# A change to a kernel

A Trainium2 kernel in raw Bass. Each change is traced through the code before it is run; then its result is given, and at the end why.

## The inputs

The reference program's inputs, by name, type and shape:

~~~text
x: float32 [16, 1024, 128]
adj: int32 [16, 1024, 1024]
L0_gnn_kernel_1: float32 [128, 256]
L0_gnn_bias_1: float32 [256]
L0_gnn_gamma_1: float32 [256]
L0_gnn_beta_1: float32 [256]
L0_gnn_kernel_2: float32 [256, 128]
L0_gnn_bias_2: float32 [128]
L0_gnn_gamma_2: float32 [128]
L0_gnn_beta_2: float32 [128]
L1_gnn_W: float32 [128, 128]
L1_gnn_a: float32 [256]
L2_gnn_a_0: float32 [128, 1]
L2_gnn_a_1: float32 [128, 1]
L2_gnn_a_2: float32 [128, 1]
L2_gnn_a_3: float32 [128, 1]
L3_gnn_W: float32 [128, 128]
L3_gnn_a: float32 [256, 1]
~~~

## The kernel

This version passes the check below. Parts that the changes do not touch are left out, as marked.

~~~python
import numpy as np
import concourse.bass as bass
from concourse import mybir
from contextlib import ExitStack
def gnn_stack_kernel(nc, x_in, adj, k1, b1, g1, be1, k2, b2, g2, be2,
                     w_l1, a_l1, a2_0, a2_1, a2_2, a2_3, w_l3, a_l3, out):
    fp32, i32 = mybir.dt.float32, mybir.dt.int32
    fp16, bf16, u8 = mybir.dt.float16, mybir.dt.bfloat16, mybir.dt.uint8
    fp8 = mybir.dt.float8e4
    EDGE, EDGE_VALUE, EDGES = 8, 2.0 ** -6, 0x08080808
    ALU = mybir.AluOpType
    ACT = mybir.ActivationFunctionType
    AXX = mybir.AxisListType.X
    P = 128
    B, N, D = x_in.shape
    T = N // P
# ... lines 17 to 21 left out
    LN_EPS, BN_EPS, SLOPE = 1e-5, 1e-3, 0.2
# ... lines 23 to 30 left out
    with ctx:
# ... lines 32 to 63 left out
        ps = ctx.enter_context(nc.psum_tensor("ps", [P, 8, HALF], fp32))
# ... lines 65 to 116 left out
        RSCALE = 1024.0
        ROW_MAX = 6e4
        X0W = 2 * P + 1
        GW = P + 1
# ... lines 121 to 123 left out
        with ExitStack() as a_ctx:
# ... lines 125 to 146 left out
            with nc.Block() as block:
# ... lines 148 to 226 left out
                def _(act):
                    def normed(b, t0, t1):
                        if t0 == 0:
                            act.wait_ge(a_shift, b + 1)
                        for t in range(t0, t1):
                            last = nc.scalar.activation(xa[:, t, :], xa[:, t, :], ACT.Relu, bias=sf_a[:, t:t + 1], scale=rs_a[:, t:t + 1])
                        if t1 == T:
                            last.then_inc(a_norm, 1)
# ... lines 235 to 315 left out
        with ExitStack() as m_ctx:
# ... lines 317 to 323 left out
            with nc.Block() as block:
# ... lines 325 to 329 left out
                def _(pe):
                    pe.wait_ge(m_eg, 1)
                    nc.tensor.transpose(ps[0:1, 0, 0:P], eg[:, P:GW], ident[:, :]).then_inc(m_row_made, 1)
# ... lines 333 to 349 left out
                def _(dve):
# ... lines 351 to 354 left out
                    nc.vector.tensor_tensor(cov[:, :], eg[:, 0:P], ps[:, 1, 0:P], ALU.subtract).then_inc(m_cov, 1)
# ... lines 356 to 358 left out
                    nc.vector.tensor_scalar(var_1[:, :], ps[:, 3, 0:O2], 0.0, BN_EPS, ALU.max, ALU.add).then_inc(m_var, 1)
# ... lines 360 to 382 left out
        with ExitStack() as b_ctx:
# ... lines 384 to 397 left out
            with nc.Block() as block:
# ... lines 399 to 420 left out
                def _(dve):
                    def graph(b, par, fresh):
# ... lines 423 to 438 left out
                        nc.vector.tensor_tensor(row_lo[:, par, :, :], row[:, :, :], row_hi[:, par, :, :], ALU.subtract).then_inc(b_lo, 1)
                    def stats(b, par):
                        dve.wait_ge(b_pT, b + 1)
                        for c in range(CH):
                            last = nc.vector.bn_stats(stats_2[:, bass.ds(b * CH + c, 1), :].rearrange("p a s -> p (a s)"),
                                                      pT_b[:, par, c * HALF:(c + 1) * HALF])
                        last.then_inc(b_stats, 1)
# ... lines 446 to 454 left out
                def _(act):
# ... lines 456 to 460 left out
                    def people(b, par, k, fresh):
# ... lines 462 to 465 left out
                        nc.scalar.activation(pT_b[:, par, :], psP[par], ACT.Identity, bias=b2_sb[:, 0:1],
                                             scale=1.0 / (RSCALE * EDGE_VALUE)).then_inc(b_pT, 1)
# ... lines 468 to 480 left out
                def _(pe):
                    def rows(b, par, k, fresh):
                        pe.wait_ge(b_whT_in[par], (k + 1) * 16)
                        if not fresh:
                            pe.wait_ge(b_row, b)
                        for t in range(T):
                            last = nc.tensor.matmul(psR[:, t * P:t * P + P], whT_b[:, par, t * P:t * P + P], k12[:, :],
                                                    start=True, stop=True)
                        last.then_inc(b_row_made, 1)
# ... lines 490 to 543 left out
        STEEP = 2.0 ** 64
        TINY = 1e-37
        PW = P + 1
        XW = 2 * PW
        MR = 4
        PAIRS = T // 2
        with ExitStack() as c_ctx:
            def sbc(name, shape, dt=fp32):
                return sb(name, shape, dt, c_ctx)
            def csem(name):
                return stage_sem(name)
            cases = ("A", "C")
# ... lines 556 to 560 left out
            wts = sbc("wts", [P, T, N])
            ring = {x: sbc(f"ring_{x}", [P, MR, N], u8) for x in cases}
            ring_int = {x: ring[x][:, :, :].bitcast(i32) for x in cases}
            off = sbc("off", [P, T, N], u8)
            off_int, off_fp8 = off[:, :, :].bitcast(i32), off[:, :, :].bitcast(fp8)
            lk = sbc("lk", [P, 2, N])
            xA, xB = ([sbc(f"{n}{k}", [P, T, P]) for k in range(2)] for n in ("xA", "xB"))
            xC = [sbc(f"xC{k}", [P, T, P]) for k in range(3)]
            qT = sbc("qT", [P, N])
            hN, hT = sbc("hN", [P, T, P]), sbc("hT_c", [P, N])
# ... lines 571 to 577 stand in the diff
            quo = sbc("quo", [P, T, PW])
# ... lines 579 to 585 stand in the diff
            te, us = sbc("te", [P, T]), sbc("us", [P, T])
            arg = sbc("arg", [P, 4, T])
            steep_t = {x: sbc(f"steep_t_{x}", [P, T]) for x in cases}
            ex = {x: sbc(f"ex_{x}", [P, 4, T]) for x in cases}
            rec = sbc("rec", [P, T])
            recB = sbc("recB", [P, T])
            v2 = sbc("v2", [P, 2, 2])
# ... lines 593 to 597 left out
            mv_2, sc_2, sh_2, vr_2, rs_2 = sbc("mv_2", [P, 2]), sbc("sc_2", [P, 1]), sbc("sh_2", [P, 1]), sbc("vr_2", [P, 1]), sbc("rs_2", [P, 1])
            log_x = sbc("log_x", [P, 1])
            S = {}
            for x in cases:
                for n in ("var", "rstd", "shift", "h", "hT_made", "hT", "s_made", "s_row", "peak", "top_made", "top", "cols_made",
                          "cols", "steep", "args", "exp", "ind", "wh_made", "prod", "hi", "fac", "below", "mask", "tile", "up", "agg",
                          "done"):
                    S[x, n] = csem(f"{x}_{n}")
                S[x, "ring"] = [csem(f"{x}_ring{k}") for k in range(2)]
            for n in ("q_in", "q", "qT_made", "x1"):
# ... lines 608 to 614 stand in the diff
            S["C", "out"] = [csem(f"C_out{k}") for k in range(3)]
            (c_var, c_rstd, c_arow_made, c_atop, c_atop_made, c_norms, c_wok) = (csem(n) for n in (
                "c_var", "c_rstd", "c_arow_made", "c_atop", "c_atop_made", "c_norms", "c_wok"))
            def half(bank):
                return ps[:, bank:bank + 2, :]
            P_SLOTS = [half(4).rearrange("p a b -> p (a b)"), half(6).rearrange("p a b -> p (a b)")]
            Q_SLOTS = [half(0), half(2)]
# ... lines 622 to 631 stand in the diff
                    pool.wait_ge(c_var, 1)
                    pool.tensor_tensor(rs_2[:, :], vr_2[:, :], mhalf[:, 0:1], ALU.pow).then_inc(c_rstd, 1)
                @block.tensor
# ... lines 635 to 641 left out
                def _(dve):
                    nc.vector.bn_aggr(mv_2[:, :], stats_2[:, :, :].rearrange("p n s -> p (n s)"))
                    dve.drain()
                    nc.vector.tensor_scalar(vr_2[:, :], mv_2[:, 1:2], BN_EPS, None, ALU.add).then_inc(c_var, 1)
# ... lines 646 to 649 left out
                    nc.vector.tensor_reduce(wsum[:, 0:1], wsq[:, :], AXX, ALU.add)
                    dve.drain()
                    nc.vector.tensor_tensor(wsq[:, :], w3T[:, :], w3T[:, :], ALU.mult)
                    dve.drain()
# ... lines 654 to 660 stand in the diff
                    dve.wait_ge(c_atop_made, 1)
                    nc.vector.tensor_copy(bound_B[:, :], ps[:, 1, 0:1])
                    dve.drain()
# ... lines 664 to 666 left out
                    nc.vector.tensor_tensor(sc_2[:, :], rs_2[:, :], g2_sb[:, :], ALU.mult)
# ... lines 668 to 683 left out
            with nc.Block() as block:
                @block.sync
                def _(sp):
                    def load_mask(x, b, p):
                        if b * PAIRS + p >= 2:
                            sp.wait_ge(S[x, "mask"], b * PAIRS + p - 1)
                        sp.dma_start(ring[x][:, 2 * (p % 2):2 * (p % 2) + 2, :], maskT_dram[b, :, 2 * p:2 * p + 2, :]) \
                            .then_inc(S[x, "ring"][p % 2], 16)
                    def load_off(b, h):
                        if b > 0:
                            sp.wait_ge(S["B", "gram"], (b - 1) * T + 4 * h + 4)
                        sp.dma_start(off[:, 4 * h:4 * h + 4, :], maskT_dram[b, :, 4 * h:4 * h + 4, :]).then_inc(S["B", "ring"][h], 16)
                    def load_q(b):
                        if b > 0:
                            sp.wait_ge(S["A", "qT_made"], b)
                        sp.dma_start(qT[:, :], pTf_dram[b]).then_inc(S["A", "q_in"], 16)
                    def load_x(b):
                        if b > 1:
                            sp.wait_ge(S["A", "done"], b - 1)
                        sp.dma_start(xA[b % 2][:, :, :], x_v[b]).then_inc(S["A", "x_in"][b % 2], 16)
                    def save(b):
                        sp.wait_ge(S["C", "done"], b + 1)
                        sp.dma_start(out_v[b], xC[b % 3][:, :, :]).then_inc(S["C", "out"][b % 3], 16)
# ... lines 707 to 740 left out
                def _(pool):
                    def rstd(x, b):
                        pool.wait_ge(S[x, "var"], b + 1)
                        pool.tensor_tensor(rs_c[x][:, :], rs_c[x][:, :], mhalf[:, :], ALU.pow).then_inc(S[x, "rstd"], 1)
                    for i in range(-1, B + 1):
                        if i + 1 < B:
                            rstd("A", i + 1)
                        if 0 <= i < B:
                            rstd("B", i)
                        if 0 <= i - 1:
# ... lines 751 to 758 stand in the diff
                        for t in range(T):
                            nc.vector.bn_aggr(mv_c[x][:, t, :], st_c[x][:, t, :])
                        dve.drain()
                        nc.vector.tensor_scalar(rs_c[x][:, :], mv_c[x][:, :, 1], LN_EPS, None, ALU.add).then_inc(S[x, "var"], 1)
                    def shifts(x, b):
# ... lines 764 to 776 stand in the diff
                        dve.drain()
                        nc.vector.reduce_max(peak[x][:, :], cols[x][:, :, 0], AXX).then_inc(S[x, "peak"], 1)
                        nc.vector.tensor_scalar(steep_t[x][:, :], cols[x][:, :, 0], STEEP, None, ALU.mult).then_inc(S[x, "steep"], 1)
                    def exponents(x, b):
                        dve.wait_ge(S[x, "top_made"], b + 1)
                        nc.vector.reduce_max(top[:, :], TOPS[x], AXX).then_inc(S[x, "top"], 1)
# ... lines 783 to 787 left out
                        nc.vector.tensor_scalar(arg[:, 1, :], te[:, :], SLOPE, LOG_X, ALU.mult, ALU.add)
                        nc.vector.tensor_scalar(arg[:, 2, :], us[:, :], 0.0, None, ALU.min)
                        nc.vector.tensor_scalar(arg[:, 3, :], us[:, :], -1.0, 0.0, ALU.mult, ALU.min).then_inc(S[x, "args"], 1)
                    def factors(x, b):
                        dve.wait_ge(S[x, "exp"], b + 1)
                        dve.wait_ge(S[x, "wh_made"], b + 1)
                        wh = VALUES[x].rearrange("p (t d) -> p t d", t=T)
# ... lines 795 to 802 stand in the diff
                                                ALU.subtract).then_inc(S[x, "fac"], 1)
                    def make_below(x, b, p):
                        dve.wait_ge(S[x, "ring"][p % 2], (b * (PAIRS // 2) + p // 2 + 1) * 16)
                        dve.wait_ge(S[x, "ind"], b * T + 2 * p + 2)
                        nc.vector.scalar_tensor_tensor(m_int[x][:, 1, 2 * p:2 * p + 2, :], m_int[x][:, 1, 2 * p:2 * p + 2, :], 4,
                                                       ring_int[x][:, 2 * (p % 2):2 * (p % 2) + 2, :],
                                                       ALU.logical_shift_right, ALU.bitwise_and).then_inc(S[x, "below"], 1)
                    def make_above(x, b, p):
                        dve.wait_ge(S[x, "below"], b * PAIRS + p + 1)
                        nc.vector.tensor_tensor(m_int[x][:, 0, 2 * p:2 * p + 2, :], ring_int[x][:, 2 * (p % 2):2 * (p % 2) + 2, :],
                                                m_int[x][:, 1, 2 * p:2 * p + 2, :], ALU.bitwise_xor).then_inc(S[x, "mask"], 1)
                    def gather(x, b, c):
                        dve.wait_ge(S[x, "up"], b * T + c + 1)
                        nc.vector.scalar_tensor_tensor(agg[:, c, :], Q_SLOTS[c % 2][:, 1, 0:XW], ex[x][:, 3, c:c + 1], up_part[:, c % 2, :],
                                                       ALU.mult, ALU.add).then_inc(S[x, "agg"], 1)
# ... lines 818 to 826 left out
                    def complement(b, h):
                        dve.wait_ge(S["B", "ring"][h], (b + 1) * 16)
                        nc.vector.tensor_scalar(off_int[:, 4 * h:4 * h + 4, :], off_int[:, 4 * h:4 * h + 4, :], EDGES, None,
                                                ALU.bitwise_xor).then_inc(S["B", "off"], 1)
                    def weights(b, j):
                        dve.wait_ge(S["B", "exps"], b * T + j + 1)
                        nc.vector.scalar_tensor_tensor(wts[:, j, :], lk[:, j % 2, :], 1.0, wts[:, j, :], ALU.max,
                                                       ALU.mult).then_inc(S["B", "wts"], 1)
                    def averages(b, m):
                        dve.wait_ge(S["B", "tile"], b * T + 2 * m + 2)
                        r = recB[:, 2 * m:2 * m + 2]
                        nc.vector.tensor_scalar(r.unsqueeze(2), Q_SLOTS[m % 2][:, :, P:PW], TINY, None, ALU.max)
                        dve.drain()
                        nc.vector.reciprocal(r, r)
                        dve.drain()
                        for c in (2 * m, 2 * m + 1):
# ... lines 843 to 851 stand in the diff
                        AA, GW, CA, nextA, post = 0 <= i < B, 1 <= i <= B, 2 <= i <= B + 1, i + 1 < B, 3 <= i <= B + 2
                        old = neg = None
                        if post:
# ... lines 855 to 867 stand in the diff
                            dve.drain()
                            nc.vector.scalar_tensor_tensor(old[:, :, :], quo[:, :, 0:P], 0.0, old[:, :, :], ALU.max, ALU.add)
                        if GW:
                            weights(i - 1, 3)
# ... lines 872 to 920 stand in the diff
                                last = nc.vector.scalar_tensor_tensor(xB[i % 2][:, c, :], quo[:, c, 0:P], rec[:, c:c + 1],
                                                                      xA[i % 2][:, c, :], ALU.mult, ALU.add)
                            last.then_inc(S["A", "done"], 1)
                        if GW:
                            if i > 3:
                                dve.wait_ge(S["C", "out"][(i - 1) % 3], (i - 1) // 3 * 16)
# ... lines 927 to 945 stand in the diff
                        if nextA:
                            exponents("A", i + 1)
# ... lines 948 to 980 stand in the diff
                def _(act):
                    def up(x, b, c, before):
                        act.wait_ge(S[x, "tile"], b * T + c + 1)
                        if c >= 2:
                            act.wait_ge(S[x, "agg"], b * T + c - 1)
# ... lines 986 to 997 stand in the diff
                            act.wait_ge(S[other, "wh_made"], used)
                        nc.scalar.activation(hT[:, :], TURNS[x], ACT.Relu).then_inc(S[x, "hT"], 1)
                    def keep_s(b):
                        act.wait_ge(S["C", "s_made"], b + 1)
                        if b > 0:
                            act.wait_ge(S["C", "ind"], b * T)
                        nc.scalar.copy(s_row[:, :], S_ROWS["C"]).then_inc(S["C", "s_row"], 1)
                    def indicate(x, b, j):
                        if j == 0:
                            if b > 0:
                                act.wait_ge(S[x, "tile"], b * T)
                            act.wait_ge(S[x, "steep"], b + 1)
                            if x == "C":
                                act.wait_ge(S["C", "s_row"], b + 1)
                            else:
                                act.wait_ge(S["A", "s_made"], b + 1)
                        src = s_row[:, :] if x == "C" else S_ROWS["A"]
                        nc.scalar.activation(m_fp8[x][:, 1, j, :], src, ACT.Identity, bias=steep_t[x][:, j:j + 1],
                                             scale=STEEP, saturate=False).then_inc(S[x, "ind"], 1)
                    def exps(x, b):
                        act.wait_ge(S[x, "args"], b + 1)
                        if b > 0:
                            act.wait_ge(S[x, "agg"], b * T)
                        nc.scalar.activation(ex[x][:, :, :], arg[:, :, :], ACT.Exp).then_inc(S[x, "exp"], 1)
                    def high(x, b, k):
                        act.wait_ge(S[x, "prod"], 2 * b + k + 1)
                        nc.scalar.copy(fac[x][:, k, :, 0:PW], prod[:, k, :, :]).then_inc(S[x, "hi"], 1)
                    def score_exps(b, j):
                        act.wait_ge(S["B", "gram"], b * T + j + 1)
                        if j == 0 and b > 0:
                            act.wait_ge(S["B", "tile"], b * T)
                        if j == 0 and b > 2:
                            act.wait_ge(S["C", "done"], b - 2)
                        if b * T + j >= 2:
                            act.wait_ge(S["B", "wts"], b * T + j - 1)
                        nc.scalar.activation(lk[:, j % 2, :], P_SLOTS[j % 2], ACT.Exp, scale=1.0 - SLOPE)
                        nc.scalar.activation(wts[:, j, :], P_SLOTS[j % 2], ACT.Exp, bias=shiftB[:, 0:1],
                                             scale=SLOPE).then_inc(S["B", "exps"], 1)
                    def run(i):
                        AA, GW, CA, nextA, post = 0 <= i < B, 1 <= i <= B, 2 <= i <= B + 1, i + 1 < B, 3 <= i <= B + 2
                        for j in range(T):
# ... lines 1039 to 1087 stand in the diff
                def _(pe):
                    free_p, free_q = [None, None], [None, None]
                    def take(free, slot, used, count):
# ... lines 1091 to 1093 left out
                    def attend(x, b, c):
# ... lines 1095 to 1097 left out
                        for k in range(2):
                            for j in range(T):
                                if c == 0 and k == 0 and j % 2 == 0:
                                    pe.wait_ge(S[x, "mask"], b * PAIRS + j // 2 + 1)
# ... lines 1102 to 1110 left out
                    def turn_h(x, b, src, free, slot, used):
                        take(free, slot, S[x, used], b + 1)
                        pe.wait_ge(S[x, "h"], b + 1)
                        for t in range(T):
                            last = nc.tensor.transpose(TURNS[x][:, t * P:t * P + P], src[:, t, 0:P], ident[:, :])
                        last.then_inc(S[x, "hT_made"], 1)
                    def columns(x, b, free, slot):
                        take(free, slot, S[x, "cols"], b + 1)
                        pe.wait_ge(S[x, "hT"], b + 1)
                        for t in range(T):
                            last = nc.tensor.matmul(COLS[x][:, 2 * t:2 * t + 2], hT[:, t * P:t * P + P], v2[:, cases.index(x), :],
                                                    start=True, stop=True)
                        last.then_inc(S[x, "cols_made"], 1)
                    def rows(x, b, free, slot, used, count):
                        take(free, slot, used, count)
                        pe.wait_ge(S[x, "cols"], b + 1)
                        for t in range(T):
                            last = nc.tensor.transpose(S_ROWS[x][:, t * P:t * P + P], cols[x][:, t, 1:2].to_broadcast([P, P]), ident[:, :])
                        last.then_inc(S[x, "s_made"], 1)
                    def highest(x, b, free, slot):
                        take(free, slot, S[x, "top"], b + 1)
                        pe.wait_ge(S[x, "peak"], b + 1)
                        nc.tensor.transpose(TOPS[x], peak[x][:, 0:1].to_broadcast([P, P]), ident[:, :]).then_inc(S[x, "top_made"], 1)
                    def values(x, b, free, slot):
                        take(free, slot, S[x, "prod"], 2 * b + 2)
                        for t in range(T):
                            last = nc.tensor.matmul(VALUES[x][:, t * P:t * P + P], hT[:, t * P:t * P + P], w_use[:, cases.index(x), :],
                                                    start=True, stop=True)
                        last.then_inc(S[x, "wh_made"], 1)
                    def gram(b, j):
                        take(free_p, j % 2, S["B", "exps"], b * T + j + 1)
                        if j == 0:
                            pe.wait_ge(S["B", "lo"], b + 1)
                        if j % 4 == 0:
                            pe.wait_ge(S["B", "off"], 2 * b + j // 4 + 1)
                        for c in range(CH):
# ... lines 1147 to 1149 left out
                            nc.tensor.matmul(P_SLOTS[j % 2][:, cs], ag_hi[:, js], g_lo[:, cs], start=False, stop=False)
                            nc.tensor.matmul(P_SLOTS[j % 2][:, cs], ag_lo[:, js], g_hi[:, cs], start=False, stop=False)
                            last = nc.tensor.matmul(P_SLOTS[j % 2][:, cs], pen_id[:, :], off_fp8[:, j, cs], start=False, stop=True)
                        last.then_inc(S["B", "gram"], 1)
                    def weigh(b, c):
                        if c % 2 == 0:
                            take(free_q, c // 2 % 2, S["B", "done"], b * (T // 2) + c // 2 + 1)
# ... lines 1157 to 1163 stand in the diff
                        AA, GW, CA, nextA = 0 <= i < B, 1 <= i <= B, 2 <= i <= B + 1, i + 1 < B
                        for j in range(T):
# ... lines 1166 to 1203 stand in the diff
        limit = sb("limit", [P, 6])
        fine = sb("fine", [P, 1])
        apart = sb("apart", [P, NT])
# ... lines 1207 to 1267 left out
        def any_norm_dve(dve, count):
# ... lines 1269 to 1274 left out
            nc.vector.tensor_scalar(lrs[:, :], lmv[:, :, 1], LN_EPS, None, ALU.add).then_inc(var_ready, 1)
# ... lines 1276 to 1381 left out
        with nc.Block() as block:
# ... lines 1383 to 1404 left out
            def _(dve):
                with dve.If(dve.value_load(redo[0:1, 0:1]) != 0):
# ... lines 1407 to 1409 left out
                    nc.vector.tensor_scalar(rs1[:, :], mv1[:, :, 1], BN_EPS, None, ALU.add).then_inc(var1, 1)
# ... lines 1411 to 1468 left out
        with nc.Block() as block:
# ... lines 1470 to 1496 left out
            def norm_dve(dve, count):
# ... lines 1498 to 1503 left out
                nc.vector.tensor_scalar(lrs[:, :], lmv[:, :, 1], LN_EPS, None, ALU.add).then_inc(var3, 1)
# ... lines 1505 to 1511 left out
            def _(dve):
                with dve.If(dve.value_load(redo[0:1, 0:1]) != 0):
                    nc.vector.bn_aggr(mv2[:, 0, :], stats2[:, :, :].rearrange("p n s -> p (n s)"))
                    dve.drain()
                    nc.vector.tensor_scalar(rs2[:, :], mv2[:, :, 1], BN_EPS, None, ALU.add).then_inc(var2, 1)
# ... lines 1517 to 1687 left out
~~~

## The check

Each version is built for the chip and then run in the instruction-level simulator with its race detector on. The run must end, and the outputs must be finite and agree with the reference within bounds. A version can fail by a data race, a semaphore race, a deadlock, NaN or inf, wrong values, a read of memory that it has not written, or a refusal by the build. The simulator fills memory that was never written with NaN and refuses most reads of bytes that still belong to an earlier tile.

## Change 1, to the kernel above

~~~diff
--- before.py
+++ after.py
@@ -571,7 +571,7 @@
             s_row = sbc("s_row", [P, N])
             fac = {x: sbc(f"fac_{x}", [P, 2, T, XW], fp16) for x in cases}
             prod = sbc("prod", [P, 2, T, PW])
-            hV = sbc("hV", [P, T, PW])
+            hV = [sbc(f"hV{k}", [P, T, PW]) for k in range(2)]
             g_hi, g_lo, ag_hi, ag_lo = (sbc(n, [P, N], fp16) for n in ("g_hi", "g_lo", "ag_hi", "ag_lo"))
             up_part = sbc("up_part", [P, 2, XW])
             agg = sbc("agg", [P, T, XW])
@@ -579,7 +579,7 @@
             st_c = {x: sbc(f"st_{x}", [P, T, 6]) for x in "ABC"}
             mv_c = {x: sbc(f"mv_{x}", [P, T, 2]) for x in "ABC"}
             rs_c = {x: sbc(f"rs_{x}", [P, T]) for x in "ABC"}
-            sf_c = {x: sbc(f"sf_{x}", [P, T]) for x in cases}
+            sf_c = {x: sbc(f"sf_{x}", [P, T]) for x in "ABC"}
             top = sbc("top", [P, 1])
             cols = {x: sbc(f"cols_{x}", [P, T, 2]) for x in cases}
             peak = {x: sbc(f"peak_{x}", [P, 1]) for x in cases}
@@ -608,7 +608,7 @@
                 S["A", n] = csem(f"A_{n}")
             for n in ("neg", "neg_exp"):
                 S["C", n] = csem(f"C_{n}")
-            for n in ("var", "rstd", "h", "hT_made", "ahi", "lo", "off", "gram", "exps", "wts", "tile", "done"):
+            for n in ("var", "rstd", "shift", "h", "hT_made", "ahi", "lo", "off", "gram", "exps", "wts", "tile", "done"):
                 S["B", n] = csem(f"B_{n}")
             S["B", "ring"] = [csem(f"B_ring{k}") for k in range(2)]
             S["A", "x_in"] = [csem(f"A_x_in{k}") for k in range(2)]
@@ -622,10 +622,10 @@
             Q_FLAT = [q.rearrange("p a b -> p (a b)") for q in Q_SLOTS]
             TURN_Q, TURN_B = P_SLOTS[0], P_SLOTS[0]
             TURNS = {"A": P_SLOTS[1], "B": TURN_B, "C": Q_FLAT[0]}
-            COLS = {"A": ps[:, 4, 0:2 * T], "C": ps[:, 2, 0:2 * T]}
-            TOPS = {"A": ps[:, 5, 0:P], "C": ps[:, 3, 0:P]}
-            S_ROWS = {"A": P_SLOTS[1], "C": Q_FLAT[0]}
-            VALUES = {"A": P_SLOTS[0], "C": Q_FLAT[1]}
+            COLS = {"A": ps[:, 6, 0:2 * T], "C": ps[:, 2, 0:2 * T]}
+            TOPS = {"A": ps[:, 7, 0:P], "C": ps[:, 3, 0:P]}
+            S_ROWS = {"A": P_SLOTS[1], "C": Q_FLAT[1]}
+            VALUES = {"A": P_SLOTS[0], "C": Q_FLAT[0]}
             with nc.Block() as block:
                 @block.gpsimd
                 def _(pool):
@@ -654,7 +654,8 @@
                     nc.vector.tensor_reduce(wsum[:, 1:2], wsq[:, :], AXX, ALU.add)
                     nc.vector.tensor_scalar(pen_id[:, :], ident[:, :], -PEN / EDGE_VALUE, None, ALU.mult)
                     nc.vector.memset(log_x[:, :], LOG_X)
-                    nc.vector.memset(hV[:, :, :], 1.0)
+                    for k in range(2):
+                        nc.vector.memset(hV[k][:, :, :], 1.0)
                     nc.vector.memset(rec_top[:, :, :], 0.0)
                     for k, m in enumerate((1, 0, 3, 2)):
                         nc.vector.tensor_copy(v2[:, k // 2, k % 2:k % 2 + 1], v_rep[:, m, 0:1])
@@ -751,8 +752,8 @@
                             rstd("C", i - 1)
                 @block.vector
                 def _(dve):
-                    def stats(x, src):
-                        for t in range(T):
+                    def stats(x, src, h):
+                        for t in range(h * T // 2, (h + 1) * T // 2):
                             nc.vector.bn_stats(st_c[x][:, t, :], src[:, t, :])
                     def moments(x):
                         dve.drain()
@@ -764,13 +765,6 @@
                         dve.wait_ge(S[x, "rstd"], b + 1)
                         nc.vector.scalar_tensor_tensor(sf_c[x][:, :], mv_c[x][:, :, 0], -1.0, rs_c[x][:, :], ALU.mult,
                                                        ALU.mult).then_inc(S[x, "shift"], 1)
-                    def normed_B(b):
-                        dve.wait_ge(S["B", "rstd"], b + 1)
-                        for t in range(T):
-                            nc.vector.tensor_scalar(hV[:, t, 0:P], xB[b % 2][:, t, :], mv_c["B"][:, t, 0:1], rs_c["B"][:, t:t + 1],
-                                                    ALU.subtract, ALU.mult)
-                        dve.drain()
-                        nc.vector.tensor_scalar(hV[:, :, 0:P], hV[:, :, 0:P], 0.0, None, ALU.max).then_inc(S["B", "h"], 1)
                     def columns(x, b):
                         dve.wait_ge(S[x, "cols_made"], b + 1)
                         nc.vector.tensor_copy(cols[x][:, :, :].rearrange("p t k -> p (t k)"), COLS[x]).then_inc(S[x, "cols"], 1)
@@ -795,8 +789,8 @@
                         for k in range(2):
                             e = ex[x][:, k, :].unsqueeze(2)
                             nc.vector.tensor_copy(prod[:, k, :, P:PW], e)
-                            last = nc.vector.tensor_tensor(prod[:, k, :, 0:P], wh, e.to_broadcast([P, T, P]), ALU.mult)
-                            last.then_inc(S[x, "prod"], 1)
+                            nc.vector.tensor_tensor(prod[:, k, :, 0:P], wh, e.to_broadcast([P, T, P]), ALU.mult) \
+                                .then_inc(S[x, "prod"], 1)
                     def low(x, b, k):
                         dve.wait_ge(S[x, "hi"], 2 * b + k + 1)
                         nc.vector.tensor_tensor(fac[x][:, k, :, PW:XW], prod[:, k, :, :], fac[x][:, k, :, 0:PW],
@@ -843,9 +837,10 @@
                             last = nc.vector.scalar_tensor_tensor(xC[b % 3][:, c, :], Q_SLOTS[m % 2][:, c % 2, 0:P], recB[:, c:c + 1],
                                                                   xB[b % 2][:, c, :], ALU.mult, ALU.add)
                         last.then_inc(S["B", "done"], 1)
-                    def split_B(b):
+                    def split_g(b):
                         dve.wait_ge(S["B", "ahi"], b + 1)
                         nc.vector.tensor_tensor(g_lo[:, :], TURN_B, g_hi[:, :], ALU.subtract)
+                    def split_ag(b):
                         nc.vector.scalar_tensor_tensor(ag_lo[:, :], TURN_B, a2_use[:, 0:1], ag_hi[:, :], ALU.mult,
                                                        ALU.subtract).then_inc(S["B", "lo"], 1)
                     def run(i):
@@ -855,13 +850,16 @@
                             old, neg = xC[(i - 3) % 3], lk[:, 0, :].rearrange("p (t d) -> p t d", t=T)
                         if post:
                             quotients(2)
-                            for c in range(T):
-                                nc.vector.tensor_scalar(quo[:, c, 0:P], quo[:, c, 0:P], rec[:, c:c + 1], None, ALU.mult)
+                            nc.vector.tensor_tensor(quo[:, :, 0:P], quo[:, :, 0:P], rec[:, :].unsqueeze(2).to_broadcast([P, T, P]),
+                                                    ALU.mult)
                         if GW:
                             weights(i - 1, 0)
                             weights(i - 1, 1)
                         if CA:
                             columns("C", i - 2)
+                        if nextA:
+                            dve.wait_ge(S["A", "q_in"], (i + 2) * 16)
+                            nc.vector.tensor_scalar(qT[:, :], qT[:, :], sc_2[:, 0:1], sh_2[:, 0:1], ALU.mult, ALU.add).then_inc(S["A", "q"], 1)
                         if GW:
                             weights(i - 1, 2)
                         if post:
@@ -872,49 +870,42 @@
                         if CA:
                             exponents("C", i - 2)
                         if GW:
-                            for j in range(4, T):
-                                weights(i - 1, j)
-                        if nextA:
-                            dve.wait_ge(S["A", "q_in"], (i + 2) * 16)
-                            nc.vector.tensor_scalar(qT[:, :], qT[:, :], sc_2[:, 0:1], sh_2[:, 0:1], ALU.mult, ALU.add).then_inc(S["A", "q"], 1)
+                            weights(i - 1, 4)
+                            weights(i - 1, 5)
                         if CA:
                             factors("C", i - 2)
+                        if GW:
+                            weights(i - 1, 6)
+                            weights(i - 1, 7)
                         if post:
                             dve.drain()
                             nc.vector.tensor_scalar(neg, quo[:, :, 0:P], 0.0, None, ALU.min).then_inc(S["C", "neg"], 1)
                         for c in range(T):
                             if AA:
                                 gather("A", i, c)
-                            if c == 1 and nextA:
+                            if c == 0 and nextA:
                                 dve.wait_ge(S["A", "x_in"][(i + 1) % 2], ((i + 1) // 2 + 1) * 16)
                                 dve.wait_ge(S["A", "qT_made"], i + 2)
                                 nc.vector.tensor_tensor(xA[(i + 1) % 2][:, :, :], xA[(i + 1) % 2][:, :, :],
                                                         TURN_Q.rearrange("p (t d) -> p t d", t=T), ALU.add).then_inc(S["A", "x1"], 1)
+                            if c == 1 and nextA:
+                                dve.drain()
+                                stats("A", xA[(i + 1) % 2], 0)
                             if c == 2 and nextA:
-                                dve.drain()
-                                stats("A", xA[(i + 1) % 2])
-                            if c == 3:
-                                if nextA:
-                                    moments("A")
-                                if CA:
-                                    make_below("C", i - 2, 0)
-                            if c == 4:
-                                if CA:
-                                    make_above("C", i - 2, 0)
-                                    low("C", i - 2, 0)
+                                stats("A", xA[(i + 1) % 2], 1)
+                            if c == 3 and nextA:
+                                moments("A")
+                            if c == 4 and CA:
+                                low("C", i - 2, 0)
+                            if c == 5:
                                 if nextA:
                                     shifts("A", i + 1)
-                            if c == 5 and CA:
-                                low("C", i - 2, 1)
-                            if c == 6:
                                 if CA:
-                                    make_below("C", i - 2, 1)
-                                if post:
-                                    dve.wait_ge(S["C", "neg_exp"], i - 2)
-                                    nc.vector.scalar_tensor_tensor(old[:, :, :], neg, -1.0, old[:, :, :], ALU.add,
-                                                                   ALU.add).then_inc(S["C", "done"], 1)
+                                    low("C", i - 2, 1)
+                            if c == 6 and CA:
+                                make_below("C", i - 2, 0)
                             if c == 7 and CA:
-                                make_above("C", i - 2, 1)
+                                make_above("C", i - 2, 0)
                         if AA:
                             quotients(0)
                             for c in range(T):
@@ -927,19 +918,27 @@
                             averages(i - 1, 0)
                         if AA:
                             dve.drain()
-                            stats("B", xB[i % 2])
+                            stats("B", xB[i % 2], 0)
+                            stats("B", xB[i % 2], 1)
+                            moments("B")
+                        if CA:
+                            make_below("C", i - 2, 1)
+                            make_above("C", i - 2, 1)
+                        if GW:
+                            averages(i - 1, 1)
+                        if AA:
+                            shifts("B", i)
+                        if post:
+                            dve.wait_ge(S["C", "neg_exp"], i - 2)
+                            nc.vector.scalar_tensor_tensor(old[:, :, :], neg, -1.0, old[:, :, :], ALU.add,
+                                                           ALU.add).then_inc(S["C", "done"], 1)
                         if CA:
                             make_below("C", i - 2, 2)
-                        if AA:
-                            moments("B")
-                        if GW:
-                            averages(i - 1, 1)
-                        if CA:
                             make_above("C", i - 2, 2)
-                            make_below("C", i - 2, 3)
                         if nextA:
                             columns("A", i + 1)
                         if CA:
+                            make_below("C", i - 2, 3)
                             make_above("C", i - 2, 3)
                         if GW:
                             averages(i - 1, 2)
@@ -948,33 +947,42 @@
                         if AA:
                             complement(i, 0)
                             complement(i, 1)
+                        if nextA:
+                            factors("A", i + 1)
                         if GW:
                             averages(i - 1, 3)
                             nc.vector.tensor_tensor(rec_top[:, 1, :], rec_top[:, 1, :], recB[:, :], ALU.max)
-                        if nextA:
-                            factors("A", i + 1)
-                        if AA:
-                            normed_B(i)
-                        if GW:
-                            dve.drain()
-                            stats("C", xC[(i - 1) % 3])
-                            moments("C")
                         for c in range(T):
                             if CA:
                                 gather("C", i - 2, c)
-                            if nextA:
-                                if c < 2:
-                                    low("A", i + 1, c)
-                                if c >= 1 and c % 2 == 1:
-                                    make_below("A", i + 1, c // 2)
-                                if c >= 2 and c % 2 == 0:
-                                    make_above("A", i + 1, c // 2 - 1)
-                            if c == 2 and GW:
-                                shifts("C", i - 1)
+                            if c == 0 and GW:
+                                dve.drain()
+                                stats("C", xC[(i - 1) % 3], 0)
+                            if c == 1 and GW:
+                                stats("C", xC[(i - 1) % 3], 1)
+                            if c == 2:
+                                if GW:
+                                    moments("C")
+                                if nextA:
+                                    make_below("A", i + 1, 0)
+                            if c == 3 and nextA:
+                                make_above("A", i + 1, 0)
+                                make_below("A", i + 1, 1)
+                            if c == 4 and nextA:
+                                make_above("A", i + 1, 1)
+                                low("A", i + 1, 0)
+                            if c == 5:
+                                if GW:
+                                    shifts("C", i - 1)
+                                if AA:
+                                    split_g(i)
                             if c == 6 and AA:
-                                split_B(i)
-                        if nextA:
-                            make_above("A", i + 1, PAIRS - 1)
+                                split_ag(i)
+                            if c == 7 and nextA:
+                                low("A", i + 1, 1)
+                                for p in (2, 3):
+                                    make_below("A", i + 1, p)
+                                    make_above("A", i + 1, p)
                     for i in range(-1, B + 3):
                         run(i)
                 @block.scalar
@@ -986,12 +994,20 @@
                         elif before:
                             act.wait_ge(S[before[0], "agg"], before[1] * T + T - 1 + c)
                         nc.scalar.mul(up_part[:, c % 2, :], Q_SLOTS[c % 2][:, 0, 0:XW], ex[x][:, 2, c:c + 1]).then_inc(S[x, "up"], 1)
-                    def normed(x, b, src):
-                        act.wait_ge(S[x, "shift"], b + 1)
-                        for t in range(T):
-                            last = nc.scalar.activation(hN[:, t, :], src[:, t, :], ACT.Identity, bias=sf_c[x][:, t:t + 1],
-                                                        scale=rs_c[x][:, t:t + 1])
-                        last.then_inc(S[x, "h"], 1)
+                    def normed(x, b, src, h):
+                        if h == 0:
+                            act.wait_ge(S[x, "shift"], b + 1)
+                        if h == 0 and x == "B" and b > 1:
+                            act.wait_ge(S["B", "tile"], (b - 1) * T)
+                        for t in range(h * T // 2, (h + 1) * T // 2):
+                            if x == "B":
+                                last = nc.scalar.activation(hV[b % 2][:, t, 0:P], src[:, t, :], ACT.Relu, bias=sf_c[x][:, t:t + 1],
+                                                            scale=rs_c[x][:, t:t + 1])
+                            else:
+                                last = nc.scalar.activation(hN[:, t, :], src[:, t, :], ACT.Identity, bias=sf_c[x][:, t:t + 1],
+                                                            scale=rs_c[x][:, t:t + 1])
+                        if h == 1:
+                            last.then_inc(S[x, "h"], 1)
                     def relu_hT(x, b, other, used):
                         act.wait_ge(S[x, "hT_made"], b + 1)
                         if used > 0:
@@ -1039,49 +1055,54 @@
                             if GW:
                                 score_exps(i - 1, j)
                             if CA:
-                                if j == 0:
+                                if j == 1:
                                     relu_hT("C", i - 2, "A", min(i + 1, B))
-                                if j == 2:
-                                    keep_s(i - 2)
                                 if j == 4:
                                     exps("C", i - 2)
+                                if j == 5:
+                                    keep_s(i - 2)
                         for c in range(T):
                             if AA:
                                 up("A", i, c, ("C", i - 3) if i >= 3 else ("A", i - 1) if i >= 1 else None)
                             if CA:
-                                if c < 4:
-                                    indicate("C", i - 2, c)
+                                if c < 2:
+                                    high("C", i - 2, c)
                                 elif c < 6:
-                                    high("C", i - 2, c - 4)
-                                else:
                                     indicate("C", i - 2, c - 2)
-                            if c == 4 and post:
-                                act.wait_ge(S["C", "neg"], i - 2)
-                                nc.scalar.activation(lk[:, 0, :], lk[:, 0, :], ACT.Exp).then_inc(S["C", "neg_exp"], 1)
-                        if nextA:
-                            normed("A", i + 1, xA[(i + 1) % 2])
+                            if c >= 6 and nextA:
+                                normed("A", i + 1, xA[(i + 1) % 2], c - 6)
+                        if post:
+                            act.wait_ge(S["C", "neg"], i - 2)
+                            nc.scalar.activation(lk[:, 0, :], lk[:, 0, :], ACT.Exp).then_inc(S["C", "neg_exp"], 1)
                         if CA:
-                            indicate("C", i - 2, 6)
-                            indicate("C", i - 2, 7)
+                            indicate("C", i - 2, 4)
                         if nextA:
                             relu_hT("A", i + 1, "C", min(i - 1, B))
+                        if CA:
+                            for j in (5, 6, 7):
+                                indicate("C", i - 2, j)
+                        if AA:
+                            normed("B", i, xB[i % 2], 0)
+                            normed("B", i, xB[i % 2], 1)
+                        if nextA:
+                            exps("A", i + 1)
                             indicate("A", i + 1, 0)
-                            exps("A", i + 1)
-                            for j in range(1, 4):
-                                indicate("A", i + 1, j)
                             high("A", i + 1, 0)
+                            indicate("A", i + 1, 1)
                             high("A", i + 1, 1)
+                            indicate("A", i + 1, 2)
+                            indicate("A", i + 1, 3)
                         for c in range(T):
                             if CA:
                                 up("C", i - 2, c, ("A", i) if AA else ("C", i - 3))
                             if c < 4 and nextA:
                                 indicate("A", i + 1, c + 4)
-                            if c == 5 and AA:
+                            if c == 4 and AA:
                                 act.wait_ge(S["B", "hT_made"], i + 1)
                                 nc.scalar.copy(g_hi[:, :], TURN_B)
                                 nc.scalar.mul(ag_hi[:, :], TURN_B, a2_use[:, 0:1]).then_inc(S["B", "ahi"], 1)
-                        if GW:
-                            normed("C", i - 1, xC[(i - 1) % 3])
+                            if c >= 6 and GW:
+                                normed("C", i - 1, xC[(i - 1) % 3], c - 6)
                     for i in range(-1, B + 3):
                         run(i)
                 @block.tensor
@@ -1157,7 +1178,7 @@
                         for j in range(T):
                             if c == 0:
                                 pe.wait_ge(S["B", "wts"], b * T + j + 1)
-                            last = nc.tensor.matmul(Q_SLOTS[c // 2 % 2][:, c % 2, 0:PW], wts[:, j, c * P:c * P + P], hV[:, j, :],
+                            last = nc.tensor.matmul(Q_SLOTS[c // 2 % 2][:, c % 2, 0:PW], wts[:, j, c * P:c * P + P], hV[b % 2][:, j, :],
                                                     start=(j == 0), stop=(j == T - 1))
                         last.then_inc(S["B", "tile"], 1)
                     def run(i):
@@ -1166,38 +1187,38 @@
                             if GW:
                                 gram(i - 1, j)
                             if CA:
-                                if j == 0:
+                                if j == 1:
                                     turn_h("C", i - 2, hN, free_q, 0, "hT")
                                 if j == 2:
                                     columns("C", i - 2, free_q, 1)
+                                    values("C", i - 2, free_q, 0)
                                 if j == 3:
-                                    rows("C", i - 2, free_q, 0, S["C", "s_row"], i - 1)
                                     highest("C", i - 2, free_q, 1)
-                                if j == 5:
-                                    values("C", i - 2, free_q, 1)
+                                if j == 4:
+                                    rows("C", i - 2, free_q, 1, S["C", "s_row"], i - 1)
                         for c in range(T):
                             if AA:
                                 attend("A", i, c)
-                            if c == 1 and nextA:
+                            if c == 0 and nextA:
                                 turn_q(i + 1)
                         for c in range(T):
                             if GW:
                                 weigh(i - 1, c)
                             if nextA:
-                                if c == 0:
+                                if c == 1:
                                     turn_h("A", i + 1, hN, free_p, 1, "hT")
-                                if c == 2:
-                                    columns("A", i + 1, free_p, 0)
+                                if c == 3:
+                                    columns("A", i + 1, free_p, 1)
+                                    values("A", i + 1, free_p, 0)
                                 if c == 4:
+                                    highest("A", i + 1, free_p, 1)
+                                if c == 5:
                                     rows("A", i + 1, free_p, 1, S["A", "ind"], (i + 2) * T)
-                                    highest("A", i + 1, free_p, 0)
-                                if c == 6:
-                                    values("A", i + 1, free_p, 0)
                         for c in range(T):
                             if CA:
                                 attend("C", i - 2, c)
-                            if c == 3 and AA:
-                                turn_h("B", i, hV, free_p, 0, "lo")
+                            if c == 1 and AA:
+                                turn_h("B", i, hV[i % 2], free_p, 0, "lo")
                     for i in range(-1, B + 2):
                         run(i)
         retire_sems()
~~~

### Trace

1. Hunks in order, with T=8, PAIRS=4, N=1024.
- `hV` becomes two tiles of 8*129*4 = 4128 bytes.
- `sf_c` gains B (32 bytes); semaphore `B_shift` is added.
- PSUM views: COLS A to bank 6, TOPS A to bank 7, S_ROWS C to banks 2-3, VALUES C to banks 0-1.
- Both `hV` tiles are memset to 1.0.
- `stats` works in halves; `normed_B` leaves the vector queue.
- `factors` increments directly; `split_B` splits in two.
- The post multiply becomes one broadcast `tensor_tensor`; q moves before `weights(i-1, 2)`.
- The A gather loop, the averages section and the C gather loop are reordered on vector.
- Scalar: `normed` takes halves and covers B; relu, keep_s, exps, high and indicate are reordered.
- PE: `weigh` and `turn_h("B")` use `hV[b % 2]`; PSUM slot use follows the new views.

2. New name `hV[k]`. Columns 0:P are written by scalar `normed("B")`, column P by the memset in the earlier Block. Could normed B(b) overwrite rows that weigh(b-2) still reads? `act.wait_ge(S["B", "tile"], (b - 1) * T)` gives 8 at b=2, which is weigh(0) complete, and 16 at b=3. For b=0 and b=1 each buffer is fresh. weigh(b) reads after PE has itself waited on B `h` = b+1 in `turn_h`. Both directions close.

3. The removed `normed_B` carried the B rstd wait. `shifts("B", i)` waits `rstd` >= i+1, writes `sf_c["B"]` and increments `B_shift`; scalar waits on it at h==0. xB[i%2] was written before that increment. Could moments B(i+1) overwrite `rs_c["B"]` while scalar still reads it? Scalar h(i) -> PE hT_made -> scalar ahi -> `dve.wait_ge(S["B", "ahi"], b + 1)` in `split_g(i)`, one trip earlier. Ordered. The same chain covers `sf_c["B"]`.

4. PSUM for A, middle trip. gram 7 used P1 (banks 6,7). `turn_h("A")` at c==1 takes P1 on exps. `columns` at c==3 writes bank 6 after hT; `values` writes banks 4-5 after x1, since turn_q used P0. `highest` takes P1 with count `cols`, so the vector copy of bank 6 has ended. `rows` takes P1 on `top`, so TOPS in bank 7 has been read. The next gram on P1 waits for `ind` = (i+2)*T, and turn_h B on P0 for `prod`. The body of `take` is left out, but its arguments name the right last readers.

5. PSUM for C. turn_h takes Q0 at j==1; columns Q1 and values Q0 at j==2, after hT; highest on Q1 after cols; rows on Q1 after top, with reader count `s_row` = i-1. attend A then finds `prod` on Q0 and `s_row` on Q1. `keep_s` runs at scalar j==5 and the first indicate C at c==2 waits `s_row`. Banks are clean.

6. Does the first phase hang? Vector: weights 0, 1, columns C, q, weights 2 and 3, exponents C, weights 4 and 5, factors C, weights 6 and 7. columns C needs PE at j==2, hence exps of j=0 and relu_hT at scalar j==1: available. exponents C needs PE j==3, and gram 3 needs only exps of j=1. Scalar exps C at j==4 needs `args`; score_exps 4 needs wts 3, already done. rows C at PE j==4 needs `top`, given before weights 4. factors C needs exp, reached before score 5, and values from j==2. No cycle.

7. The earlier q operation waits `q_in` = (i+2)*16. `load_q(i+1)` itself waits only qT_made = i+1, met in trip i-1. Its place in the sync queue is left out; a preceding load_off(i) waiting for late gram would matter, but nothing printed shows it.

8. A gather loop. x1 at c==0 waits turn_q, which PE issues after attend 0. stats follow a drain at c==1; moments are at c==3, shifts at c==5. Scalar's normed A follows up 6, and up 6 needs agg only through 4 (`b * T + c - 1` = b*T+5 counts gathers 0..4). Shift then comes after gather 5, whose up is already issued. high C at c=0,1 precedes low C at c=4,5. make_below C 0 at c=6 needs two indicates, done by c=3. No hang.

9. Middle section. averages 0 needs tile 2. PE then waits for A `h`, from scalar without further vector work. averages 1 needs weigh 3. The old-update waits `neg_exp`, which scalar issues straight after the up loop. make_below C 2 needs ind 6, given after relu_hT A, which needs PE c==1 only. columns A needs PE c==3. averages 2 needs weigh 5, issued before rows A; highest A is fed by columns A. weigh 6 needs the done of averages 1. factors A needs exps A, behind normed B, whose shift B is already issued. averages 3 follows. Every wait points backwards.

10. `lk[:, 0, :]` is held longer, until the late old-update. Does score_exps j=0 of the next trip overwrite it? Trip 4 has b=3 and waits C done >= 1, given by trip 3's update. Trip 3 itself writes neg after weights 6 has read lk 0. Closed; xC[(i-3)%3] differs from xC[(i-1)%3], so averages do not touch it.

11. C loop. Indicates A 0..3 precede it, so make_below A 0 and 1 are served; p=2,3 come at c==7, after indicates 4..7. Both high A operations precede low A. turn_h B at c==1 needs B `h`, already issued; ahi is at scalar c==4, split_g at c==5. shifts C at c==5 precedes normed C at c==6. hN is free: relu_hT A waited for hT_made. hT reuse keeps the `wh_made` wait, and columns precede values on PE, whose matmuls finish in program order by the Trainium skill's tensor engine page.

12. `prod` is shared. factors A follows low C 1, which waited for high C 1; the next factors C follows low A 1. fac A is rewritten after exps A waited on agg of batch i. `arg` is likewise guarded, as each factors waits `exp`.

13. Last trips. At i=B-1 turn_q is absent and turn_h B finds gram's exps on P0. At i=B only GW, CA and post run, and normed C still has its shift. At i=B+2 post alone has neg and neg_exp on both engines. At i=-1 only nextA runs, with empty slots.

14. Operands: the multiply by `rec[:, :].unsqueeze(2).to_broadcast([P, T, P])` has SBUF fp32 inputs of equal shape, and a drain follows before quo is read. ACT Relu with [P,1] bias and scale is legal. Space grows by 4160 bytes; the total cannot be formed from the printed lines.

15. Forecast: no fault is found. The riskiest new access is scalar's write of `hV[b % 2]`, closed by the `tile` wait of (b-1)*T. Residual risk lies in the unseen sync order and the space total. The version is expected to pass.

Verdict before the run: it passes the check (chance of passing: 84 in 100).

### Result

The version passed the check. It also gave the right result on a Trainium2 chip.

## Why change 1 passed

A near version failed with a data race:

~~~text
RaceCondition: Single-core race (core 0)
READ(xC0) without proper synchronization with prior op WRITE(xC0) which is DVE instruction #1316, but this READ is only synchronized with DVE instructions through #1315.
Prior Instruction I-8703 : DVE TensorScalarPtr out=[dt.float32@xC0_set+768:[[1024, 128], [1, 128]]] in=[dt.float32@ps_set+1024:[[4096, 128], [1, 128]], dt.float32@recB_set+6:[[8, 128], [1, 1]], dt.float32@xB0_set+768:[[1024, 128], [1, 128]]] op0=AluOpType.mult reverse0=False op1=AluOpType.add reverse1=False apply_transpose=False is_tensor_scalar_addr=False is_scalar_tensor_tensor=True is_tensor_tensor_scan=False negate_second_output=False 
[cut]
~~~

From that version to this one:

~~~diff
--- before.py
+++ after.py
@@ -957,4 +957,5 @@
                                 gather("C", i - 2, c)
                             if c == 0 and GW:
+                                dve.drain()
                                 stats("C", xC[(i - 1) % 3], 0)
                             if c == 1 and GW:
~~~

The easiest place to break is the vector queue reading its own fresh `xC`. `averages(i - 1, 3)` writes columns c=6 and c=7 of `xC[b % 3]`, and `stats("C", ...)` then reads that buffer. Before the change, `factors("A", i + 1)`, `normed_B(i)` and a `dve.drain()` under `if GW:` stood between them. The change moves `factors` ahead of `averages(i - 1, 3)`, removes `normed_B` with its own drain, and puts `stats` inside the C gather loop. The `dve.drain()` under `if c == 0 and GW:` now gives the order.

The near version lacks exactly that line. Its message names a write at `xC0_set+768` with `recB_set+6` and `ps_set+1024`: 6*128 = 768, so c=6, m=3, bank 2. The reader is not named. It is likely `bn_stats` of t=6, in the second half. Columns 0 to 5 are covered by the drains inside the later `averages` calls. c=6 comes after the last of these, which fits "only synchronized with DVE instructions through #1315".

The rule, from the message, is that program order on DVE does not order a read after a write. The Trainium skill's VectorE page also says a same-engine read-after-write is not safe by itself. Its measured stale reads were between consecutive operations, and other operations intervene here. The near version on a chip: not run.

The trace in hindsight. The forecast rested on steps 2 to 13, whose semaphore, slot and buffer counts hold when recounted. None of them tested the `xC` read after `averages(i - 1, 3)`. Step 11 walks the C loop without naming `dve.drain()` at c == 0, and step 8 names a drain only for the A statistics. Step 15 ranks the `hV[b % 2]` write as riskiest. That write is sound, but the place the near version broke was left untested. Step 7 leaned on the left-out sync order, step 4 on the left-out body of `take`, and step 14 left the space total open. The pass settles these for the build and the simulator, and the separate chip result showed right values.

To carry over. When a block moves on the vector queue, list each read of bytes written earlier on that queue, and find the drain or semaphore wait after the last write. Check above all where a removed block held a drain.
